# A change to a kernel

A Trainium2 kernel in raw Bass. Each change is traced through the code before it is run; then its result is given, and at the end why.

## The inputs

The reference program's inputs, by name, type and shape:

~~~text
L0_attn_x: float32 [8, 256, 256]
L0_attn_Wq: float32 [256, 2048]
L0_attn_Wk: float32 [256, 512]
L0_attn_Wv: float32 [256, 512]
L0_attn_Wo: float32 [2048, 256]
L0_ffn_Wr: float32 [8, 256]
L0_ffn_Wg: float32 [8, 176, 256]
L0_ffn_Wu: float32 [8, 176, 256]
L0_ffn_Wd: float32 [8, 256, 176]
L0_ffn_Wsg: float32 [352, 256]
L0_ffn_Wsu: float32 [352, 256]
L0_ffn_Wsd: float32 [256, 352]
L0_c: float32 [8, 256]
L0_wmod: float32 [256, 1536]
L1_attn_wq_codes: float32 [256, 2048]
L1_attn_wq_scales: float32 [8, 2048]
L1_attn_bq: float32 [2048]
L1_attn_wk_codes: float32 [256, 2048]
L1_attn_wk_scales: float32 [8, 2048]
L1_attn_bk: float32 [2048]
L1_attn_wv_codes: float32 [256, 2048]
L1_attn_wv_scales: float32 [8, 2048]
L1_attn_bv: float32 [2048]
L1_attn_wo_codes: float32 [2048, 256]
L1_attn_wo_scales: float32 [64, 256]
L1_attn_bo: float32 [256]
L1_ffn_router_w: float32 [8, 256]
L1_ffn_down_w: float32 [8, 16, 256]
L1_ffn_up_w: float32 [8, 256, 16]
L1_c: float32 [8, 256]
L1_wmod: float32 [256, 1536]
~~~

## The kernel

This version passes the check below. Parts that the changes do not touch are left out, as marked.

~~~python
from contextlib import ExitStack
import concourse.bass as bass
from concourse import mybir
from concourse.alu_op_type import AluOpType as ALU
F32 = mybir.dt.float32
F32R = mybir.dt.float32r
U32 = mybir.dt.uint32
ACT = mybir.ActivationFunctionType
AX = mybir.AxisListType
P = 128
B, S, D = 8, 256, 256
TOK = 2 * S
NP = B // 2
NT = TOK // P
NC = D // P
# ... lines 16 to 28 left out
SA, CA, GA, SB, CB, GB = range(6)
PASSES = ((1, 0), (0, 1), (0, 0))
PIECE = 512
# ... lines 32 to 50 left out
class NormSems:
    def __init__(self, sem, name, residual=True, norm=True):
        self.residual = residual
        if residual:
            self.scaled = sem(name + "_branch_scaled")
            self.back = sem(name + "_branch_turned")
            self.x_new = sem(name + "_x_new")
        if not norm:
            return
        self.mod = sem(name + "_mod_copied")
# ... lines 61 to 64 left out
        self.xhat = sem(name + "_xhat")
# ... lines 66 to 70 left out
def scale_branch(act, s, p, y_of, gate, bias, ys, batches=2):
    for c in range(NC):
        for b in range(batches):
            kw = {} if bias is None else {"bias": bias[:, c, b:b + 1]}
            act.activation(ys[:, c, b * S:(b + 1) * S], y_of(c, b), ACT.Identity,
                           scale=gate[:, c, b:b + 1], **kw).then_inc(s.scaled, 1)
# ... lines 77 to 82 left out
def turn_branch(pe, s, p, ys, ident, banks):
    pe.wait_ge(s.scaled, p * 4 + 4)
    for half in range(2):
        turn_half(pe, s, half, ys, ident, banks[half])
def add_half(dve, s, p, half, x, bank):
    dve.wait_ge(s.back, p * 2 + (half + 1))
    xs = x[:, 2 * half:2 * half + 2, :].rearrange("p t d -> p (t d)")
    dve.tensor_tensor(xs, xs, bank[:, :], ALU.add).then_inc(s.x_new, 1)
def add_branch(dve, s, p, x, banks):
    for half in range(2):
        add_half(dve, s, p, half, x, banks[half])
def norm_stats(dve, s, p, x, tmp):
    if s.residual:
        hold(dve, s.x_new, p * 2 + 2, s.passed)
    for t in range(NT):
        dve.bn_stats(tmp.stats[:, t, :], x[:, t, :]).then_inc(s.stats, 1)
    hold(dve, s.stats, p * 4 + 4, s.passed)
    for t in range(NT):
        dve.bn_aggr(tmp.mv[:, t, :], tmp.stats[:, t, :]).then_inc(s.aggr, 1)
    dve.wait_ge(s.aggr, p * 4 + 4)
    dve.tensor_scalar(tmp.var[:, :], tmp.mv[:, :, 1], EPS, None, ALU.add).then_inc(s.var, 1)
# ... lines 104 to 106 left out
def norm_scale(dve, s, p, x, tmp):
    dve.wait_ge(s.rstd, p + 1)
    for t in range(NT):
        dve.tensor_scalar(tmp.xhat[:, t, :], x[:, t, :], tmp.mv[:, t, 0:1], tmp.rstd[:, t:t + 1],
                          ALU.subtract, ALU.mult).then_inc(s.xhat, 1)
def norm_dve(dve, s, p, x, tmp):
    norm_stats(dve, s, p, x, tmp)
    norm_scale(dve, s, p, x, tmp)
def turn_chunk(pe, s, c, tmp, ident, bank):
    for t in range(NT):
        mm = pe.transpose(bank[:, t * P:(t + 1) * P], tmp.xhat[:, t, c * P:(c + 1) * P], ident[:, :])
    mm.then_inc(s.turned, 1)
def turn_norm(pe, s, p, tmp, ident, banks):
    pe.wait_ge(s.xhat, p * 4 + 4)
    for c in range(NC):
        turn_chunk(pe, s, c, tmp, ident, banks[c])
def modulate_chunk(act, s, p, c, shift, scale1, tmp, bank):
    act.wait_ge(s.turned, p * 2 + (c + 1))
    for b in range(2):
        act.activation(tmp.h[:, c, b * S:(b + 1) * S], bank[:, b * S:(b + 1) * S],
                       ACT.Identity, bias=shift[:, c, b:b + 1],
                       scale=scale1[:, c, b:b + 1]).then_inc(s.h, 1)
def modulate(act, s, p, shift, scale1, tmp, banks):
    for c in range(NC):
        modulate_chunk(act, s, p, c, shift, scale1, tmp, banks[c])
def split_chunk(dve, s, p, c, tmp, hT):
    hold(dve, s.h, p * 4 + (2 * c + 2), s.passed)
    dve.tensor_copy(hT[:, 0, c, :], tmp.h[:, c, :]).then_inc(s.hi, 1)
# ... lines 135 to 137 left out
def split_h(dve, s, p, tmp, hT):
    for c in range(NC):
        split_chunk(dve, s, p, c, tmp, hT)
def copy_mod(dve, s, p, mod, cur):
    dve.tensor_copy(cur[:, :, :], mod[:, :, bass.ds(p * 2, 2)]).then_inc(s.mod, 1)
# ... lines 143 to 148 left out
        self.xhat = sb("xhat", [P, NT, D])
        self.h = sb("h_full", [P, NC, TOK])
def kinds(cur, kind):
    return cur[:, kind * NC:(kind + 1) * NC, :]
# ... lines 153 to 235 left out
def ge(eng, sem, value):
    if not isinstance(value, int) or value > 0:
        eng.wait_ge(sem, value)
def hold(eng, sem, value, passed):
    eng.wait_ge(sem, value)
    eng.sem_inc(passed)
def turns(pair):
    return (pair + 1) % 2 if isinstance(pair, int) else pair - 1
def other(pair):
    return pair % 2 if isinstance(pair, int) else pair * -1 + 2
def has(pair, by):
    return not isinstance(pair, int) or 0 <= pair + by < NP
def over_pairs(eng, group, body):
    body(group, 0)
    with eng.Fori(1, NP - 1) as p:
        body(group, p)
    body(group, NP - 1)
# ... lines 253 to 259 left out
class Attention:
    def __init__(self, nc, ctx, held, layer, nq, nk, vcols, score_cols):
        def sb(n, shape, dt=F32):
            return ctx.enter_context(nc.sbuf_tensor(f"a{layer}_{n}", shape, dt))
        def sem(n):
            held.append(nc.alloc_semaphore(f"a{layer}_{n}"))
            return held[-1]
# ... lines 267 to 286 left out
        self.sb, self.sem = sb, sem
# ... lines 288 to 411 left out
def attention0(nc, held, wbuf, h_dram, w_dram, yacc, bank, const):
# ... lines 413 to 417 left out
    b_q, b_k, b_s, b_t, b_o, b_y = bank[0], bank[1], bank[2:4], bank[4], bank[5], bank[6:8]
# ... lines 419 to 424 left out
    with ExitStack() as ctx:
        a = Attention(nc, ctx, held, 0, HG, 2, HD, cols)
        hT = a.sb("hT", [P, 2, NC, TOK], F32R)
# ... lines 428 to 434 left out
        def _(sp):
# ... lines 436 to 448 left out
        def _(pe):
# ... lines 450 to 483 left out
            def body(group, pair):
# ... lines 485 to 524 left out
        def _(act):
# ... lines 526 to 541 left out
            def body(group, pair):
# ... lines 543 to 579 left out
        def _(dve):
# ... lines 581 to 587 left out
            def turn_hi(turn, dst, reader):
                ge(dve, a.s_mm, reader)
# ... lines 590 to 598 left out
            def k_hi(group, pair, buf):
                step = step_of(group, pair)
                turn_hi(k_turn(step), a.kT[:, buf, 0, :], (step - 1) * HG * 2)
            def body(group, pair):
                step = step_of(group, pair)
                nxt, prev = after(group, pair), before(group, pair)
                for h in range(HG):
# ... lines 606 to 615 left out
                    if h == 2 and nxt is not None:
                        k_hi(*nxt, other(pair))
# ... lines 618 to 638 left out
                    if h == 1 and prev is not None:
                        a.take_sums(dve, step_of(*prev), *prev, yacc, b_y)
                    a.probs_lo(dve, n, 1, b_t, cols)
            k_direct(0, 0)
            k_hi(0, 0, turns(0))
# ... lines 644 to 650 left out
            for group in range(NG):
                over_pairs(dve, group, body)
            a.out_lo(dve, slot_of(last_slot), HG - 1, b_o, None)
            a.take_sums(dve, NG * NP - 1, NG - 1, NP - 1, yacc, b_y)
        @block.gpsimd
        def _(pool):
            def rotate(turn, sin, dst):
                pool.wait_ge(rot_half, turn * 2 + 2)
                for i in range(2):
                    half = turned[:, i * S:(i + 1) * S]
# ... lines 661 to 664 left out
                ge(pool, rot_lo, turn)
# ... lines 666 to 672 left out
            def k(group, pair, buf):
                rotate(k_turn(step_of(group, pair)), const.sin_k, a.kT[:, buf, :, :])
            def body(group, pair):
                nxt = after(group, pair)
                q((group, pair, 3))
                if nxt is not None:
                    k(*nxt, other(pair))
                    for h in range(3):
                        q((*nxt, h))
            k(0, 0, turns(0))
            for h in range(3):
                q((0, 0, h))
            for group in range(NG):
                over_pairs(pool, group, body)
def attention1(nc, held, wbuf, hT2, hv, h_dram, w_dram, yacc, bank, const):
# ... lines 688 to 692 left out
    b_qk, b_s, b_t, b_o, b_y = bank[0:2], bank[2:4], bank[4], bank[5], bank[6:8]
# ... lines 694 to 698 left out
    with ExitStack() as ctx:
        a = Attention(nc, ctx, held, 1, 2, 2, HG * HD, cols)
        buf = (a.qT, a.kT)
# ... lines 702 to 706 left out
        def _(sp):
# ... lines 708 to 711 left out
            for it in range(NG * NP):
                if it:
                    sp.wait_ge(a.h_loaded, it * 16)
                ge(sp, a.k_mm, (it - 1) * HG)
                sp.dma_start(hT2[:, turns(it % NP), :, :, :].bitcast(F32).rearrange("p a c t -> p (a c t)"),
                             h_dram[it % NP]).then_inc(a.h_loaded, 16)
                ge(sp, a.v_mm, it * NT)
# ... lines 719 to 721 left out
                if it % NP == 1 and group < NG:
                    ge(sp, a.o_mm, (group - 1) * NP * HG)
                    weights(group)
        @block.tensor
        def _(pe):
            def qk(where, i, turn):
# ... lines 728 to 734 left out
                else:
                    ge(pe, lo_done[i], slot_of(where))
                w_of = (wts.q, wts.k)[i]
                split_matmuls(pe, b_qk[i][:, :],
                              [(lambda hl, c=c: w_of(wbuf[group % 2], hl, c, h),
                                lambda hl, c=c: hT2[:, turn, hl, c, :]) for c in range(NC)]
# ... lines 741 to 765 left out
            def out(where):
                group, pair, h = where
                a.project_out(pe, slot_of(where), h, step_of(group, pair), wts, wbuf[group % 2], b_y)
            def body(group, pair):
                for h in range(HG):
                    n = slot_of((group, pair, h))
                    fetch, head = ahead(group, pair, h, 2), ahead(group, pair, h, 1)
                    last, last2 = back(group, pair, h, 1), back(group, pair, h, 2)
                    turn = turns(pair) if h < 2 else other(pair)
                    if head is not None:
                        scores(head, 0)
                    if fetch is not None:
                        qk(fetch, Q, turn)
                    if last is not None:
                        pv(last)
                    a.turn_probs(pe, n, h, 0, t_parts, b_t, const.ident)
                    if fetch is not None:
                        qk(fetch, K, turn)
                    if head is not None:
                        scores(head, 1)
                    if h == 0:
                        v(group, pair, 0)
                        v(group, pair, 1)
                    if last2 is not None:
                        out(last2)
                    if h == 0:
                        v(group, pair, 2)
                        v(group, pair, 3)
                    a.turn_probs(pe, n, h, 1, t_parts, b_t, const.ident)
            for h in range(2):
                qk((0, 0, h), Q, turns(0))
                qk((0, 0, h), K, turns(0))
            for b in range(2):
                scores(first, b)
            for group in range(NG):
                over_pairs(pe, group, body)
# ... lines 802 to 805 left out
        def _(act):
            def qk(where, i):
                n = slot_of(where)
                act.wait_ge(mm_done[i], n + 1)
                ge(act, a.s_mm, n * 2 - 2)
                act.activation(buf[i][:, where[2] % 2, 0, :], b_qk[i][:, :], ACT.Identity,
                               bias=bias(i, where)).then_inc(hi_done[i], 1)
            def v(step, t):
                act.wait_ge(a.v_mm, step * NT + (t + 1))
                ge(act, a.pv_mm, step * HG * 2)
# ... lines 816 to 818 left out
            def body(group, pair):
                step = step_of(group, pair)
                for h in range(HG):
                    n = slot_of((group, pair, h))
                    fetch, head, last = ahead(group, pair, h, 2), ahead(group, pair, h, 1), back(group, pair, h, 1)
                    if head is not None:
                        exponentials(head, 0)
                    if fetch is not None:
                        qk(fetch, Q)
                    if last is not None:
                        a.out_hi(act, slot_of(last), last[2], b_o, bias(2, last))
                    a.probs_hi(act, n, 0, b_t, cols)
                    if fetch is not None:
                        qk(fetch, K)
                    if head is not None:
                        exponentials(head, 1)
                    if h == 0:
                        for t in range(NT):
                            v(step, t)
                    a.probs_hi(act, n, 1, b_t, cols)
# ... lines 839 to 843 left out
            for group in range(NG):
                over_pairs(act, group, body)
            a.out_hi(act, slot_of(final), HG - 1, b_o, bias(2, final))
        @block.vector
        def _(dve):
            def qk(where, i):
                dve.wait_ge(hi_done[i], slot_of(where) + 1)
                dst = buf[i][:, where[2] % 2, :, :]
# ... lines 852 to 858 left out
            def body(group, pair):
                step = step_of(group, pair)
                for h in range(HG):
                    n = slot_of((group, pair, h))
                    fetch, head, last = ahead(group, pair, h, 2), ahead(group, pair, h, 1), back(group, pair, h, 1)
                    if head is not None:
                        a.maxima(dve, slot_of(head), 0, s_parts, b_s)
                    for b in range(2):
                        a.inverses(dve, n, h, b)
                        a.normalize_dve(dve, n, h, b, s_parts)
                    if fetch is not None:
                        qk(fetch, Q)
                    if last is not None:
                        a.out_lo(dve, slot_of(last), last[2], b_o, bias(2, last))
                    a.probs_lo(dve, n, 0, b_t, cols)
                    if head is not None:
                        a.maxima(dve, slot_of(head), 1, s_parts, b_s)
                    if fetch is not None:
                        qk(fetch, K)
                    if h == 0:
                        for t in range(NT):
                            v(step, t)
                    if h == 1 and before(group, pair) is not None:
                        prev = before(group, pair)
                        a.take_sums(dve, step_of(*prev), *prev, yacc, b_y)
                    a.probs_lo(dve, n, 1, b_t, cols)
# ... lines 885 to 889 left out
            for group in range(NG):
                over_pairs(dve, group, body)
            a.out_lo(dve, slot_of(final), HG - 1, b_o, bias(2, final))
            a.take_sums(dve, NG * NP - 1, NG - 1, NP - 1, yacc, b_y)
STAGES = 3
def piece0(ins, group, i):
# ... lines 896 to 898 left out
    if i == 2:
        return [(at, D, w.rearrange("(c p) n -> p c n", p=P)[:, :, group * HD:(group + 1) * HD])
                for at, w in ((0, wk), (D, wv))]
    h = group * HG + (i - 3) * 2
    return [(0, PIECE, wo[h * HD:(h + 2) * HD, :].rearrange("(h p) n -> p h n", p=P))]
def start(nc, held, ins, persistent, x_all, h_dram, w_dram, bank):
    rb_gu, rb_d, dd, wr, mod, gbo, const = (persistent[k] for k in
                                            ("gu", "down", "small", "routers", "mod", "gbo", "const"))
    with ExitStack() as ctx:
        def sb(n, shape, dt=F32):
            return ctx.enter_context(nc.sbuf_tensor("s_" + n, shape, dt))
        def sem(n):
            held.append(nc.alloc_semaphore("s_" + n))
            return held[-1]
        c_rows = sb("c_rows", [B, 2, D])
        c_silu = sb("c_silu", [B, 2, D])
        c_T = sb("c_T", [P, 2 * NC * B])
        wmod = sb("wmod", [P, NC, 6 * D])
        rows = sb("rows", [3 * HEADS + NC, P])
        r_rows = sb("r_rows", [E, 2, D])
        raw_g = sb("raw_g", [P, NR, D])
        raw_u = sb("raw_u", [P, NR, D])
        raw_d = sb("raw_d", [P, NC, NR * P])
        raw_s = sb("raw_s", [P, 2, NSH, D])
        raw_sd = sb("raw_sd", [P, NC, FS])
        raw_small = sb("raw_small", [P, D])
# ... lines 925 to 930 left out
        hT = sb("hT", [P, 2, NC, TOK], F32R)
        cur = sb("cur", [P, 6 * NC, 2])
        tmp = NormTiles(lambda n, s: sb(n, s))
# ... lines 934 to 948 left out
        SOURCES = [2 if i == 2 else 1 for _, i in PIECES]
        block = ctx.enter_context(nc.Block())
        @block.sync
        def _(sp):
# ... lines 953 to 958 left out
            for i, k in enumerate(("bq", "bk", "bv", "bo")):
# ... lines 960 to 1009 left out
        def _(pe):
# ... lines 1011 to 1066 left out
            with pe.Fori(0, NP) as p:
                turn_norm(pe, n_, p, tmp, const.ident, bank[5:7])
        def weight_parts(n):
# ... lines 1070 to 1074 left out
            if n < 2 * NJ:
                j, w = n - NJ, width(n - NJ)
                return src[0:w, 0:D], [rb_d[0:w, hl, j, :] for hl in range(2)]
            return src[:, :], [dd[:, hl, :] for hl in range(2)]
        @block.scalar
        def _(act):
# ... lines 1081 to 1087 left out
            for n in range(NJ + NJ + 1):
                act.wait_ge(s_wT, n + 1)
                src, (hi, _) = weight_parts(n)
# ... lines 1091 to 1096 left out
            with act.Fori(0, NP) as p:
                modulate(act, n_, p, kinds(cur, SA), kinds(cur, CA), tmp, bank[5:7])
                act.wait_ge(n_.lo, p * 2 + 2)
                act.dma_start(h_dram[p], hT[:, :, :, :].bitcast(F32).rearrange("p a c t -> p (a c t)")
# ... lines 1101 to 1103 left out
        def _(dve):
# ... lines 1105 to 1118 left out
            dve.tensor_copy(mod[:, :, :, :].rearrange("p l k b -> p (l k b)"),
# ... lines 1120 to 1122 left out
            for c_kind, g_kind in ((CA, GA), (CB, GB)):
                scale = mod[:, :, c_kind * NC:(c_kind + 1) * NC, :]
                gate = mod[:, :, g_kind * NC:(g_kind + 1) * NC, :]
# ... lines 1126 to 1139 left out
            for c in range(NC):
                ga1 = mod[:, 1, GA * NC + c, :]
                ins_ = dve.tensor_scalar(gbo[:, c, :], ga1, const.biasT[:, 3 * HEADS + c:3 * HEADS + c + 1],
# ... lines 1143 to 1149 left out
            with dve.Fori(0, NP) as p:
                copy_mod(dve, n_, p, mod[:, 0], cur)
                x = x_all[:, bass.ds(p * NT, NT), :]
                norm_dve(dve, n_, p, x, tmp)
                ge(dve, s_hout, p * 16)
                split_h(dve, n_, p, tmp, hT)
        @block.gpsimd
        def _(pool):
# ... lines 1158 to 1162 left out
            with pool.Fori(0, NP) as p:
                norm_pool(pool, n_, p, tmp, const.minus_half)
def piece1(ins, group, i):
    if i < 6:
        w, c = "qkv"[i // 2], i % 2
        codes, scales = ins[f"L1_attn_w{w}_codes"], ins[f"L1_attn_w{w}_scales"]
        cols = bass.ds(group * PIECE, PIECE)
# ... lines 1170 to 1172 left out
    return ([(k * D, D, codes[bass.ds((first + k) * HD, HD), :]) for k in range(2)],
            [(k * D, D, scales[bass.ds((first + k) * 4, 4), :]) for k in range(2)])
def feed_forward0(nc, held, ins, persistent, spare, yacc, h_dram, w_dram, x_dram, bank):
    gu, down, wr, mod, const = (persistent[k] for k in ("gu", "down", "routers", "mod", "const"))
    PIECES = 8
    with ExitStack() as ctx:
        def sb(n, shape, dt=F32):
            return ctx.enter_context(nc.sbuf_tensor("f0_" + n, shape, dt))
        def sem(n):
            held.append(nc.alloc_semaphore("f0_" + n))
            return held[-1]
        x2 = sb("x", [P, 2, NT, D])
        hT2 = sb("hT", [P, 2, 2, NC, TOK], F32R)
        ys = sb("ys", [P, NC, TOK])
        cur = sb("cur", [P, 6 * NC, 2])
        cur_back = sb("cur_back", [P, 2, 6 * NC, 2])
        tmp = NormTiles(lambda n, s: sb(n, s))
        r = RouterTiles(sb)
        silu = sb("silu", [P, 2, TOK])
        prod = sb("prod", [P, 2, TOK])
        act_hl = sb("act_hl", [P, 2, 2, TOK], F32R)
# ... lines 1194 to 1196 left out
        b_g, b_u, b_w, b_r, b_y = bank[0:2], bank[2:4], bank[4], bank[5], bank[6:8]
        n1, n2 = NormSems(sem, "n1"), NormSems(sem, "n2")
        rs = RouterSems(sem, "r")
        x_in, x_out, h_out = sem("x_loaded"), sem("x_stored"), sem("h_stored")
# ... lines 1201 to 1206 left out
        p_passed, sp_passed = sem("piece_passed"), sem("sp_passed")
# ... lines 1208 to 1210 left out
        def _(sp):
# ... lines 1212 to 1215 left out
            def load_x(p, buf):
                sp.dma_start(x2[:, buf, :, :], ins["L0_attn_x"].rearrange("b s d -> (b s) d").rearrange(
                    "(g t p) d -> g p t d", p=P, t=NT)[p]).then_inc(x_in, 16)
            def store_back(p, buf):
                hold(sp, n2.x_new, p * 2 + 2, sp_passed)
                sp.dma_start(x_dram[p], x2[:, buf, :, :].rearrange("p t d -> p (t d)")).then_inc(x_out, 16)
            def store_h(p, buf):
                hold(sp, n2.lo, p * 2 + 2, sp_passed)
                sp.dma_start(h_dram[p], hT2[:, buf, :, :, :].bitcast(F32).rearrange("p a c t -> p (a c t)")
                             ).then_inc(h_out, 16)
            def body(_, p):
                for i in range(PIECES):
                    if i >= 2:
                        sp.wait_ge(p_lo, p * PIECES + i - 1)
                    code_src, scale_src = piece1(ins, p, i)
                    for at, size, src in code_src:
                        sp.dma_start(codes[:, i % 2, at:at + size], src).then_inc(p_in[i % 2], 16)
                    for at, size, src in scale_src:
                        for k in range(4):
                            sp.dma_start(scales[32 * k:32 * k + 32, i % 2, at:at + size],
                                         src[k:k + 1, :].broadcast_to([32, size])).then_inc(p_in[i % 2], 16)
                    if i:
                        store_piece(p, i - 1)
                    if i == 4 and has(p, -1):
                        store_back(p - 1, other(p))
                    if i == 5 and has(p, 1):
                        if has(p, -1):
                            hold(sp, x_out, p * 16, sp_passed)
                            hold(sp, n2.xhat, p * 4, sp_passed)
                        load_x(p + 1, other(p))
                store_piece(p, PIECES - 1)
                if has(p, -1):
                    store_h(p - 1, other(p))
            load_x(0, turns(0))
            over_pairs(sp, 0, body)
            store_back(NP - 1, turns(NP - 1))
            store_h(NP - 1, turns(NP - 1))
            sp.wait_ge(h_out, 16 * NP)
            sp.wait_ge(x_out, 16 * NP)
# ... lines 1255 to 1257 left out
        def _(pool):
            def body(_, p):
                loads = [0, 0]
                for i in range(PIECES):
                    loads[i % 2] += 5 if i < 6 else 10
                    hold(pool, p_in[i % 2], p * (LOADS * 16) + loads[i % 2] * 16, p_passed)
                    w, s_ = codes[:, i % 2, :], scales[:, i % 2, :]
                    if i < 2:
                        pool.tensor_scalar(s_, s_, SCALE, 1.0, ALU.mult, ALU.mult).then_inc(p_hi, 1)
                        pool.wait_ge(p_hi, p * (PIECES + 2) + 2 * i + 1)
                    ge(pool, p_out[i % 2], p * (PIECES // 2 * 16) + i // 2 * 16)
                    pool.tensor_tensor(split[:, i % 2, 0, :], w, s_, ALU.mult).then_inc(p_hi, 1)
                    pool.wait_ge(p_hi, p * (PIECES + 2) + (2 * i + 2 if i < 2 else i + 3))
                    pool.tensor_tensor(w, w, s_, ALU.mult).then_inc(p_w, 1)
                    pool.wait_ge(p_w, p * PIECES + i + 1)
                    pool.tensor_tensor(split[:, i % 2, 1, :], w, split[:, i % 2, 0, :].bitcast(F32),
                                       ALU.subtract).then_inc(p_lo, 1)
                    if i == 3 and has(p, -1):
                        norm_pool(pool, n2, p - 1, tmp, const.minus_half)
                if has(p, 1):
                    norm_pool(pool, n1, p + 1, tmp, const.minus_half)
            norm_pool(pool, n1, 0, tmp, const.minus_half)
            over_pairs(pool, 0, body)
            norm_pool(pool, n2, NP - 1, tmp, const.minus_half)
        @block.tensor
        def _(pe):
            def side(k, p):
                if has(p, -1):
                    q = p - 1
                    if k == 3:
                        pe.wait_ge(n2.scaled, q * 4 + 4)
                        turn_half(pe, n2, 0, ys, const.ident, b_r)
                    if k == 4:
                        pe.wait_ge(n2.x_new, q * 2 + 1)
                        turn_half(pe, n2, 1, ys, const.ident, b_r)
                    if k == 6:
                        pe.wait_ge(n2.xhat, q * 4 + 4)
                        turn_chunk(pe, n2, 0, tmp, const.ident, b_r)
                    if k == 7:
                        pe.wait_ge(n2.h, q * 4 + 2)
                        turn_chunk(pe, n2, 1, tmp, const.ident, b_r)
                if has(p, 1):
                    q = p + 1
                    if k == 8:
                        if has(p, -1):
                            pe.wait_ge(n2.h, p * 4)
                        pe.wait_ge(n1.scaled, q * 4 + 4)
                        turn_half(pe, n1, 0, ys, const.ident, b_r)
                    if k == 10:
                        pe.wait_ge(n1.x_new, q * 2 + 1)
                        turn_half(pe, n1, 1, ys, const.ident, b_r)
                    if k == 12:
                        pe.wait_ge(n1.xhat, q * 4 + 4)
                        turn_chunk(pe, n1, 0, tmp, const.ident, b_r)
                    if k == 13:
                        pe.wait_ge(n1.h, q * 4 + 2)
                        turn_chunk(pe, n1, 1, tmp, const.ident, b_r)
            def body(_, p):
                hT = hT2[:, turns(p), :, :, :]
                pe.wait_ge(n1.lo, p * 2 + 2)
                router_logits(pe, rs, hT, wr[:, 0], b_r)
                for k in range(NJ + 2):
                    if k < NJ:
                        j, w = CHUNKS[k], width(CHUNKS[k])
                        ge(pe, mul_done, p * NJ + (k - 1))
                        for i, bk in ((0, b_g[k % 2]), (2, b_u[k % 2])):
                            mm = split_matmuls(pe, bk[0:w, :], [
                                (lambda hl, c=c, i=i: gu[:, j, hl, i + c, 0:w], lambda hl, c=c: hT[:, hl, c, :])
                                for c in range(NC)])
                        mm.then_inc(gu_mm, 1)
                        if k == 0:
                            router_logits_turn(pe, rs, p, r, const.ident, b_w)
                        if k == NSH - 1:
                            router_turn(pe, rs, p, r, const.ident, b_r)
                        if k >= NSH:
# ... lines 1333 to 1336 left out
                            pe.matmul(b_w[:, :], const.sel_r[:, j * P:(j + 1) * P], r.wT[:, :],
                                      start=True, stop=True).then_inc(w_mm, 1)
                    if k >= 2:
                        j, w = CHUNKS[k - 2], width(CHUNKS[k - 2])
                        pe.wait_ge(a_lo, p * NJ + (k - 1))
                        if k == 2 and has(p, -1):
                            pe.wait_ge(n2.scaled, p * 4)
                        for c in range(NC):
                            for i, (a, m) in enumerate(PASSES):
                                mm = pe.matmul(b_y[c][:, :], down[0:w, a, j, c * P:(c + 1) * P],
# ... lines 1347 to 1350 left out
            turn_branch(pe, n1, 0, ys, const.ident, b_g)
            turn_norm(pe, n1, 0, tmp, const.ident, b_u)
            over_pairs(pe, 0, body)
            turn_branch(pe, n2, NP - 1, ys, const.ident, b_g)
            turn_norm(pe, n2, NP - 1, tmp, const.ident, b_u)
        @block.scalar
        def _(act):
            def back_scale(q):
                act.wait_ge(n2.mod, q * 2 + 2)
                act.wait_ge(y_mm, q * NJ + NJ)
                scale_branch(act, n2, q, lambda c, b: b_y[c][:, b * S:(b + 1) * S],
                             kinds(cur_back[:, 0], GB), None, ys)
            def front_scale(q):
                act.wait_ge(n1.mod, q + 1)
                scale_branch(act, n1, q, lambda c, b: yacc[:, c, bass.ds(q * TOK + b * S, S)],
                             kinds(cur, GA), None, ys)
            def side(k, p):
                if has(p, -1) and k in (6, 7):
                    modulate_chunk(act, n2, p - 1, k - 6, kinds(cur_back[:, 1], SA), kinds(cur_back[:, 1], CA),
                                   tmp, b_r)
                if has(p, 1):
                    if k == 7:
                        front_scale(p + 1)
                    if k in (12, 13):
                        modulate_chunk(act, n1, p + 1, k - 12, kinds(cur, SB), kinds(cur, CB), tmp, b_r)
            def body(_, p):
                if has(p, -1):
                    back_scale(p - 1)
                router_logits_copy(act, rs, p, r, b_r)
                for k in range(NJ + 1):
                    if k < NJ:
                        w = width(CHUNKS[k])
                        act.wait_ge(gu_mm, p * NJ + (k + 1))
                        act.activation(silu[0:w, k % 2, :], b_g[k % 2][0:w, :], ACT.Silu).then_inc(silu_done, 1)
                    if k:
                        w = width(CHUNKS[k - 1])
                        act.wait_ge(mul_done, p * NJ + k)
                        if k - 1 >= NSH:
                            act.wait_ge(gated, p * NR + (k - NSH))
                        ge(act, y_mm, p * NJ + (k - 2))
                        act.activation(act_hl[0:w, (k - 1) % 2, 0, :], prod[0:w, (k - 1) % 2, :],
                                       ACT.Identity).then_inc(a_hi, 1)
                    if k == 0:
                        router_exp(act, rs, p, r)
                    if k == NSH - 1:
                        router_copy(act, rs, p, r, b_r)
                    side(k, p)
            front_scale(0)
            modulate(act, n1, 0, kinds(cur, SB), kinds(cur, CB), tmp, b_u)
            over_pairs(act, 0, body)
            back_scale(NP - 1)
            modulate(act, n2, NP - 1, kinds(cur_back[:, 1], SA), kinds(cur_back[:, 1], CA), tmp, b_u)
        @block.vector
        def _(dve):
            def back_mod(q):
                for l in range(2):
                    copy_mod(dve, n2, q, mod[:, l], cur_back[:, l])
            def side(k, p):
                if has(p, -1):
                    q, x = p - 1, x2[:, other(p), :, :]
                    if k == 3:
                        add_half(dve, n2, q, 0, x, b_r)
                    if k == 4:
                        add_half(dve, n2, q, 1, x, b_r)
                        norm_stats(dve, n2, q, x, tmp)
                    if k == 5:
                        norm_scale(dve, n2, q, x, tmp)
                    if k in (7, 8):
                        split_chunk(dve, n2, q, k - 7, tmp, hT2[:, other(p), :, :, :])
                if has(p, 1):
                    q, x = p + 1, x2[:, other(p), :, :]
                    if k == 6:
                        copy_mod(dve, n1, q, mod[:, 0], cur)
                    if k == 9:
                        dve.wait_ge(x_in, q * 16 + 16)
                        add_half(dve, n1, q, 0, x, b_r)
                    if k == 10:
                        add_half(dve, n1, q, 1, x, b_r)
                        norm_stats(dve, n1, q, x, tmp)
                    if k == 11:
                        norm_scale(dve, n1, q, x, tmp)
                    if k == 13:
                        ge(dve, h_out, p * 16)
                        for c in range(NC):
                            split_chunk(dve, n1, q, c, tmp, hT2[:, other(p), :, :, :])
            def body(_, p):
                if has(p, -1):
                    back_mod(p - 1)
                router_shift(dve, rs, p, r, b_w)
                for k in range(NJ):
                    w = width(CHUNKS[k])
                    pr = prod[0:w, k % 2, :]
                    dve.wait_ge(silu_done, p * NJ + (k + 1))
                    ge(dve, a_hi, p * NJ + (k - 1))
                    dve.tensor_tensor(pr, b_u[k % 2][0:w, :], silu[0:w, k % 2, :], ALU.mult).then_inc(mul_done, 1)
                    if k == 1:
                        router_weights(dve, rs, p, r, const.iota8)
                    if k >= NSH:
                        dve.wait_ge(mul_done, p * NJ + (k + 1))
                        dve.wait_ge(w_mm, p * NR + (k - NSH + 1))
                        dve.tensor_tensor(pr, b_w[0:w, :], pr, ALU.mult).then_inc(gated, 1)
                    dve.wait_ge(a_hi, p * NJ + (k + 1))
                    dve.tensor_tensor(act_hl[0:w, k % 2, 1, :], pr, act_hl[0:w, k % 2, 0, :].bitcast(F32),
                                      ALU.subtract).then_inc(a_lo, 1)
                    side(k, p)
            copy_mod(dve, n1, 0, mod[:, 0], cur)
            dve.wait_ge(x_in, 16)
            x = x2[:, turns(0), :, :]
            add_branch(dve, n1, 0, x, b_g)
            norm_dve(dve, n1, 0, x, tmp)
            split_h(dve, n1, 0, tmp, hT2[:, turns(0), :, :, :])
            over_pairs(dve, 0, body)
            back_mod(NP - 1)
            x = x2[:, turns(NP - 1), :, :]
            add_branch(dve, n2, NP - 1, x, b_g)
            norm_dve(dve, n2, NP - 1, x, tmp)
            split_h(dve, n2, NP - 1, tmp, hT2[:, turns(NP - 1), :, :, :])
def feed_forward1(nc, held, persistent, yacc, x_dram, out, bank):
    small, wr, mod, gbo, const = (persistent[k] for k in ("small", "routers", "mod", "gbo", "const"))
    with ExitStack() as ctx:
        def sb(n, shape, dt=F32):
            return ctx.enter_context(nc.sbuf_tensor("f1_" + n, shape, dt))
# ... lines 1473 to 1503 stand in the diff
            with pool.Fori(0, NP) as p:
# ... lines 1505 to 1520 stand in the diff
                pe.wait_ge(a_lo, p + 1)
                for c in range(NC):
# ... lines 1523 to 1564 stand in the diff
        self.ident_r = sb("ident_r", [P, P], F32R)
        self.mask_r = sb("mask_r", [P, P], F32R)
        self.sel_r = sb("sel_r", [2 * E, (NR + 1) * P], F32R)
        self.cos_q, self.sin_q = sb("cos_q", [P, S]), sb("sin_q", [P, S])
        self.cos_k, self.sin_k = sb("cos_k", [P, S]), sb("sin_k", [P, S])
        self.iota8 = sb("iota8", [P, E])
        self.minus_half = sb("minus_half", [P, NT])
        self.biasT = sb("biasT", [P, 3 * HEADS + NC])
def release(nc, held):
    nc.clear_and_free_semaphores(held)
    nc.all_engine_barrier()
def program(nc, ins, out):
    def dram(name, shape):
        return nc.dram_tensor(name, shape, F32, kind="Internal").ap()
    h0_dram, h1_dram = dram("h0", [NP, P, 2 * NC * TOK]), dram("h1", [NP, P, 2 * NC * TOK])
    w0_dram, w1_dram = dram("w0", [NG, P, 5 * 2 * PIECE]), dram("w1", [NG, P, 8 * 2 * PIECE])
    x_dram = dram("x2", [NP, P, NT * D])
    with ExitStack() as ctx:
        def sb(n, shape, dt=F32):
            return ctx.enter_context(nc.sbuf_tensor(n, shape, dt))
        bank = [ctx.enter_context(nc.psum_tensor(f"bank{i}", [P, 512], F32)) for i in range(8)]
        rb = sb("ff_weights", [P, NJ * 8 * P + 2 * NJ * D], F32R)
        persistent = {
            "gu": rb[:, 0:NJ * 8 * P].rearrange("p (j a i w) -> p j a i w", j=NJ, a=2, i=4),
            "down": rb[:, NJ * 8 * P:NJ * 8 * P + 2 * NJ * D].rearrange("p (a j d) -> p a j d", a=2, j=NJ),
            "small": sb("ff1_weights", [P, 2, 4 * P], F32R),
            "routers": sb("routers", [P, 2, 2, NC * E], F32R),
            "mod": sb("mod", [P, 2, 6 * NC, B]),
            "gbo": sb("gbo", [P, NC, B]),
            "const": Constants(sb),
        }
        yacc = sb("yacc", [P, NC, NP * TOK])
        x_all = yacc[:, :, :].rearrange("p c t -> p (c t)").rearrange("p (t d) -> p t d", d=D)
        routers = persistent["routers"][:, :, :, :].rearrange("p l a (c e) -> p l a c e", c=NC)
        held = []
        start(nc, held, ins, persistent, x_all, h0_dram, w0_dram, bank)
        release(nc, held)
        persistent["routers"] = routers
        ra = sb("attn_weights", [P, 2 * 5 * 2 * PIECE], F32R)
        def pieces(t, at, n):
            return t[:, at:at + n * 2 * PIECE].rearrange("p (n a w) -> p n a w", n=n, a=2)
        const = persistent["const"]
        held = []
        attention0(nc, held, [pieces(ra, 0, 5), pieces(ra, 5 * 2 * PIECE, 5)], h0_dram, w0_dram, yacc, bank, const)
        release(nc, held)
        held = []
        feed_forward0(nc, held, ins, persistent, ra[:, 8 * 2 * PIECE:10 * 2 * PIECE], yacc, h1_dram, w1_dram, x_dram, bank)
        release(nc, held)
        held = []
        hv = ra[:, 8 * 2 * PIECE:10 * 2 * PIECE].rearrange("p (a c t) -> p a c t", a=2, c=NC)
        hT2 = rb[:, 8 * 2 * PIECE:12 * 2 * PIECE].rearrange("p (i a c t) -> p i a c t", i=2, a=2, c=NC)
        attention1(nc, held, [pieces(ra, 0, 8), pieces(rb, 0, 8)], hT2, hv, h1_dram, w1_dram, yacc, bank, const)
        release(nc, held)
        held = []
        feed_forward1(nc, held, persistent, yacc, x_dram, out, bank)
        release(nc, held)
# ... lines 1621 to 1626 left out
def tables():
# ... lines 1628 to 1631 left out
    angle = (inv_freq[:, None] * np.arange(S, dtype=f)[None, :]).astype(f)
    cos, sin = np.cos(angle).astype(f), np.sin(angle).astype(f)
    cos, sin = np.concatenate([cos, cos]), np.concatenate([-sin, sin])
    assert cos.shape == (2 * half, S)
# ... lines 1636 to 1645 left out
def kernel(**inputs):
# ... lines 1647 to 1656 left out
    out = nc.dram_tensor("out_0", (B, S, D), F32, kind="ExternalOutput").ap()
# ... lines 1658 to 1660 left out
~~~

## The check

Each version is built for the chip and then run in the instruction-level simulator with its race detector on. The run must end, and the outputs must be finite and agree with the reference within bounds. A version can fail by a data race, a semaphore race, a deadlock, NaN or inf, wrong values, a read of memory that it has not written, or a refusal by the build. The simulator fills memory that was never written with NaN and refuses most reads of bytes that still belong to an earlier tile.

## Change 1, to the kernel above

~~~diff
--- before.py
+++ after.py
@@ -1473,31 +1473,38 @@
         def sem(n):
             held.append(nc.alloc_semaphore("f1_" + n))
             return held[-1]
-        x = sb("x", [P, NT, D])
-        ys = sb("ys", [P, NC, TOK])
-        hT = sb("hT", [P, 2, NC, TOK], F32R)
-        cur = sb("cur", [P, 6 * NC, 2])
+        x2 = sb("x", [P, 2, NT, D])
+        hT2 = sb("hT", [P, 2, 2, NC, TOK], F32R)
+        ys, ys_back = sb("ys", [P, NC, TOK]), sb("ys_back", [P, NC, TOK])
+        cur, cur_back = sb("cur", [P, 6 * NC, 2]), sb("cur_back", [P, 6 * NC, 2])
         bo = sb("bo", [P, NC, 2])
         tmp = NormTiles(lambda n, s: sb(n, s))
         r = RouterTiles(sb)
         silu = sb("silu", [P, TOK])
         act_hl = sb("act_hl", [P, 2, TOK], F32R)
-        b_h, b_w, b_r, b_y = bank[4], bank[1], bank[5], bank[6:8]
+        b_turn, b_norm, b_w, b_h, b_r, b_y = bank[0:2], bank[2], bank[3], bank[4], bank[5], bank[6:8]
         n1, n2 = NormSems(sem, "n1"), NormSems(sem, "n2", norm=False)
         rs = RouterSems(sem, "r")
         x_in, x_out = sem("x_loaded"), sem("x_stored")
         d_mm, w_mm, y_mm = sem("down_mm"), sem("w_mm"), sem("y_mm")
         silu_done, gated, a_hi, a_lo = sem("silu"), sem("gated"), sem("a_hi"), sem("a_lo")
-        bo_done = sem("bo")
+        bo_done, back_mod, sp_passed = sem("bo"), sem("back_mod"), sem("sp_passed")
         block = ctx.enter_context(nc.Block())
         @block.sync
         def _(sp):
-            with sp.Fori(0, NP) as p:
-                ge(sp, x_out, p * 16)
-                sp.dma_start(x[:, :, :].rearrange("p t d -> p (t d)"), x_dram[p]).then_inc(x_in, 16)
-                sp.wait_ge(n2.x_new, p * 2 + 2)
+            def load(p, buf):
+                sp.dma_start(x2[:, buf, :, :].rearrange("p t d -> p (t d)"), x_dram[p]).then_inc(x_in, 16)
+            def body(_, p):
+                if has(p, 1):
+                    hold(sp, x_in, p * 16 + 16, sp_passed)
+                    if has(p, -1):
+                        hold(sp, x_out, p * 16, sp_passed)
+                    load(p + 1, other(p))
+                hold(sp, n2.x_new, p * 2 + 2, sp_passed)
                 sp.dma_start(out.rearrange("b s d -> (b s) d").rearrange("(g t p) d -> g p t d", p=P, t=NT)[p],
-                             x[:, :, :]).then_inc(x_out, 16)
+                             x2[:, turns(p), :, :]).then_inc(x_out, 16)
+            load(0, turns(0))
+            over_pairs(sp, 0, body)
             sp.wait_ge(x_out, 16 * NP)
         @block.gpsimd
         def _(pool):
@@ -1505,16 +1512,28 @@
                 norm_pool(pool, n1, p, tmp, const.minus_half)
         @block.tensor
         def _(pe):
-            with pe.Fori(0, NP) as p:
-                turn_branch(pe, n1, p, ys, const.ident, bank[0:2])
-                turn_norm(pe, n1, p, tmp, const.ident, bank[2:4])
+            def norm_chunk(q, c):
+                if c == 0:
+                    pe.wait_ge(n1.xhat, q * 4 + 4)
+                else:
+                    pe.wait_ge(n1.h, q * 4 + 2)
+                turn_chunk(pe, n1, c, tmp, const.ident, b_norm)
+            def body(_, p):
+                hT = hT2[:, turns(p), :, :, :]
                 pe.wait_ge(n1.lo, p * 2 + 2)
                 router_logits(pe, rs, hT, wr[:, 1], b_r)
                 split_matmuls(pe, b_h[:, :], [(lambda hl, c=c: small[:, hl, c * P:(c + 1) * P],
                                                lambda hl, c=c: hT[:, hl, c, :]) for c in range(NC)]
                               ).then_inc(d_mm, 1)
+                if has(p, 1):
+                    ge(pe, n2.x_new, p * 2)
+                    turn_branch(pe, n1, p + 1, ys, const.ident, b_turn)
                 router_logits_turn(pe, rs, p, r, const.ident, b_w)
+                if has(p, 1):
+                    norm_chunk(p + 1, 0)
                 router_turn(pe, rs, p, r, const.ident, b_r)
+                if has(p, 1):
+                    norm_chunk(p + 1, 1)
                 pe.wait_ge(rs.wT, p + 1)
                 pe.matmul(b_w[:, :], const.sel_r[:, NR * P:(NR + 1) * P], r.wT[:, :],
                           start=True, stop=True).then_inc(w_mm, 1)
@@ -1523,42 +1542,75 @@
                     mm = split_matmuls(pe, b_y[c][:, :], [(lambda hl: small[:, hl, (NC + c) * P:(NC + c + 1) * P],
                                                            lambda hl: act_hl[:, hl, :])])
                 mm.then_inc(y_mm, 1)
-                turn_branch(pe, n2, p, ys, const.ident, bank[0:2])
+                turn_branch(pe, n2, p, ys_back, const.ident, b_turn)
+            turn_branch(pe, n1, 0, ys, const.ident, b_turn)
+            norm_chunk(0, 0)
+            norm_chunk(0, 1)
+            over_pairs(pe, 0, body)
         @block.scalar
         def _(act):
-            with act.Fori(0, NP) as p:
-                act.wait_ge(n1.mod, p + 1)
-                act.wait_ge(bo_done, p + 1)
-                scale_branch(act, n1, p, lambda c, b: yacc[:, c, bass.ds(p * TOK + b * S, S)],
+            def front_scale(q):
+                act.wait_ge(n1.mod, q + 1)
+                act.wait_ge(bo_done, q + 1)
+                scale_branch(act, n1, q, lambda c, b: yacc[:, c, bass.ds(q * TOK + b * S, S)],
                              kinds(cur, GA), bo, ys)
-                modulate(act, n1, p, kinds(cur, SB), kinds(cur, CB), tmp, bank[2:4])
+            def front_modulate(q):
+                for c in range(NC):
+                    modulate_chunk(act, n1, q, c, kinds(cur, SB), kinds(cur, CB), tmp, b_norm)
+            def body(_, p):
                 router_logits_copy(act, rs, p, r, b_r)
+                if has(p, 1):
+                    front_scale(p + 1)
                 router_exp(act, rs, p, r)
                 act.wait_ge(d_mm, p + 1)
                 act.activation(silu[:, :], b_h[:, :], ACT.Silu).then_inc(silu_done, 1)
+                if has(p, 1):
+                    front_modulate(p + 1)
                 router_copy(act, rs, p, r, b_r)
                 act.wait_ge(gated, p + 1)
                 act.activation(act_hl[:, 0, :], silu[:, :], ACT.Identity).then_inc(a_hi, 1)
+                act.wait_ge(back_mod, p + 1)
                 act.wait_ge(y_mm, p + 1)
-                scale_branch(act, n2, p, lambda c, b: b_y[c][:, b * S:(b + 1) * S], kinds(cur, GB), None, ys)
+                scale_branch(act, n2, p, lambda c, b: b_y[c][:, b * S:(b + 1) * S], kinds(cur_back, GB), None,
+                             ys_back)
+            front_scale(0)
+            front_modulate(0)
+            over_pairs(act, 0, body)
         @block.vector
         def _(dve):
-            with dve.Fori(0, NP) as p:
-                copy_mod(dve, n1, p, mod[:, 1], cur)
-                dve.tensor_copy(bo[:, :, :], gbo[:, :, bass.ds(p * 2, 2)]).then_inc(bo_done, 1)
-                dve.wait_ge(x_in, p * 16 + 16)
-                add_branch(dve, n1, p, x, bank[0:2])
-                norm_dve(dve, n1, p, x, tmp)
-                split_h(dve, n1, p, tmp, hT)
+            def front_mod(q):
+                copy_mod(dve, n1, q, mod[:, 1], cur)
+                dve.tensor_copy(bo[:, :, :], gbo[:, :, bass.ds(q * 2, 2)]).then_inc(bo_done, 1)
+            def front_add(q, x):
+                dve.wait_ge(x_in, q * 16 + 16)
+                add_branch(dve, n1, q, x, b_turn)
+                norm_stats(dve, n1, q, x, tmp)
+            def body(_, p):
+                x, x_next = x2[:, turns(p), :, :], x2[:, other(p), :, :]
+                if has(p, 1):
+                    front_mod(p + 1)
+                dve.tensor_copy(cur_back[:, :, :], mod[:, 1, :, bass.ds(p * 2, 2)]).then_inc(back_mod, 1)
+                if has(p, 1):
+                    front_add(p + 1, x_next)
                 router_shift(dve, rs, p, r, b_w)
+                if has(p, 1):
+                    norm_scale(dve, n1, p + 1, x_next, tmp)
                 router_weights(dve, rs, p, r, const.iota8)
+                if has(p, 1):
+                    split_h(dve, n1, p + 1, tmp, hT2[:, other(p), :, :, :])
                 dve.wait_ge(silu_done, p + 1)
                 dve.wait_ge(w_mm, p + 1)
                 dve.tensor_tensor(silu[:, :], b_w[:, :], silu[:, :], ALU.mult).then_inc(gated, 1)
                 dve.wait_ge(a_hi, p + 1)
                 dve.tensor_tensor(act_hl[:, 1, :], silu[:, :], act_hl[:, 0, :].bitcast(F32),
                                   ALU.subtract).then_inc(a_lo, 1)
-                add_branch(dve, n2, p, x, bank[0:2])
+                add_branch(dve, n2, p, x, b_turn)
+            x = x2[:, turns(0), :, :]
+            front_mod(0)
+            front_add(0, x)
+            norm_scale(dve, n1, 0, x, tmp)
+            split_h(dve, n1, 0, tmp, hT2[:, turns(0), :, :, :])
+            over_pairs(dve, 0, body)
 class Constants:
     def __init__(self, sb):
         self.ident = sb("ident", [P, P])
~~~

### Trace

1. Hunks in diff order.
 - Tiles: `x2` and `hT2` gain a two-buffer index. `ys_back` and `cur_back` are new. `b_turn` = banks 0,1, `b_norm` = bank 2, `b_w` moves from bank 1 to bank 3, and `b_h` = 4, `b_r` = 5, `b_y` = 6,7 stay. New semaphores are `back_mod` and `sp_passed`.
 - SP: load of pair p+1 is issued before the store of pair p, over `x2`, `x_in`, `x_out`, `n2.x_new`.
 - PE: the n1 transposes of pair p+1 are placed inside body p, both norm chunks in bank 2, and the n2 transposes read `ys_back`.
 - ACT: `front_scale` and `front_modulate` of p+1 sit between the router parts of p.
 - DVE: `front_mod`, `front_add`, `norm_scale` and `split_h` of p+1 are interleaved the same way, and `cur_back` is filled.

2. Indices. NP = 4. `over_pairs` gives int 0, register p = 1,2, int 3. `turns` yields 1,0,1,0; `other` yields 0,1,0,1 (`pair * -1 + 2` is 1 at p=1, 0 at p=2). So `other(p)` equals `turns(p+1)` for p = 0,1,2. `has(3,1)` is false and `has(0,-1)` is false. The pairs prepared are 0 in the prologue and 1,2,3 in bodies 0,1,2: each once.

3. SP and `x2`. Load 0 goes to buffer 1. Body 0: `x_in` 16, load 1 into buffer 0, then `n2.x_new` 2, store 0 from buffer 1. Body 1: `x_in` 32, `x_out` 16, load 2 into buffer 1. Body 2: `x_in` 48, `x_out` 32, load 3 into buffer 0, over pair 1 whose store is complete. Body 3 stores only.
 Can two DMAs share a count? Loads never overlap, because `hold(sp, x_in, p * 16 + 16, sp_passed)` precedes the next. Stores 2 and 3 may overlap, but the only later wait is `x_out` 64, which needs every increment of both. The Trainium skill's DMA page warns about partial counts from two DMAs in flight; no partial threshold is waited on here.
 Does load p+1 overwrite x that DVE still reads? Pair p-1's last access is `add_branch(dve, n2, ...)`, whose `n2.x_new` gated store p-1, and its norm reads precede that on the same FIFO engine. Ordered.

4. Banks 0,1. Body p writes them for n1 of p+1 after `ge(pe, n2.x_new, p * 2)`. At p=1 this is 2: both halves of n2 pair 0 have been added. At p=0 the wait is skipped; the earlier user is n1 pair 0, and `n1.lo` 2 follows its adds.
 Then `turn_branch(pe, n2, p, ys_back, ...)` rewrites the banks. DVE must have finished the n1 adds of p+1. `norm_chunk(p + 1, 0)` waited for `n1.xhat` (p+1)*4+4, and `norm_scale` follows `hold(dve, s.x_new, ...)`. Ordered.

5. The last pair has no `ge(pe, n2.x_new, ...)`. Can body 3's n2 transposes overwrite bank 0 while DVE reads it for n2 pair 2? PE has passed `pe.wait_ge(a_lo, p + 1)` with value 4. That increment is on DVE's subtract in body 3, behind `add_branch(dve, n2, 2, ...)`. The Trainium skill's PSUM page gives the VectorE queue as strict FIFO, and its VectorE page has the next op start only after the pipe empties, unless that op is not held. Its stale-read warning concerns a consumer on the same engine before visibility; here the hazard is the earlier op's reads, which end before a later op's completion. Further, `add_half` itself waited on PE. Closed by `a_lo` 4.

6. Bank 2 holds both norm chunks. Chunk 1 of q waits `n1.h` q*4+2, the two activations of chunk 0. Chunk 0 of p+1 needs chunk 1 of p consumed: body p opened with `pe.wait_ge(n1.lo, p * 2 + 2)`, and the splits held `n1.h` p*4+4. At p=1: `lo` 4 implies `h` 8, so ACT has read pair 1. Clean.

7. Banks 3, 4, 5, 6, 7. Bank 3: `router_logits_turn` of p follows `a_lo` p, thus DVE's gated read of `b_w` in p-1. The later `sel_r` matmul follows `rs.wT` p+1, behind the shift and weights chain. Bank 4: `b_h` of p+1 follows `a_lo` of p, after silu. Bank 5: logits of p+1 follow `rs.wT` of p, which PE waited on. The norm chunks no longer touch bank 3 and do not touch bank 5. Banks 6,7: y of p+1 follows `n2.scaled` of p, waited in `turn_branch`. The router bodies are left out, but their mutual order on each engine is unchanged.

8. Normalisation tiles. `xhat` of p+1 is written after `split_h` of p held `h` p*4+4, which needs `turned` p*2+2, so PE has read pair p. `tmp.h` of p+1 is written by ACT after `turned` of p+1, which PE issues after `n1.lo` of p, so DVE's split reads are over. `mv` of p+1 is made in `front_add` and used after `router_shift`; nothing printed rewrites it between. `rstd`: Pool writes pair p+1 after `var` p+2, and DVE's `norm_scale` p is already behind `h` p*4+4.

9. `cur`, `bo`, `ys`. `front_mod(p+1)` opens DVE body p, and the previous DVE work waited for all `n1.h` of p, so ACT has used SB and CB as well as GA. `bo` was read by the same `front_scale`, ordered by `n1.scaled`, `n1.back` and the DVE add. ACT's `front_scale(p+1)` writes `ys` after `router_logits_copy` of p, whose logits come from PE after the transposes of pair p. It waits `mod` p+2 and `bo_done` p+2, both reached by `front_mod(p+1)`.

10. `cur_back` and `ys_back`. First write `dve.tensor_copy(cur_back[:, :, :], mod[:, 1, :, bass.ds(p * 2, 2)])`, shapes [128, 12, 2] both; ACT waits `back_mod` p+1. The rewrite in p+1 follows DVE's wait on `n2.back` p*2+2, which follows `n2.scaled`. `ys_back` of p is written after `y_mm` p+1, later on PE than n2's transposes of p-1.

11. `hT2`, `silu`, `act_hl`. `split_h(p+1)` fills buffer `other(p)`, last read by PE in body p-1. DVE waited `silu_done` p there, behind `d_mm` p, the last matmul reading it; the logits matmuls precede in PE order. `silu` of p+1 follows `y_mm` p+1, hence `a_lo`. `act_hl` of p+1 follows the same `y_mm`.

12. Is there a cycle in body p? DVE supplies `mod`, `bo_done`, `back_mod`. PE does logits and `d_mm`. ACT copies logits, then scales p+1. PE turns the branch; DVE adds and takes stats. PE turns logits (ACT's copy is done); DVE shifts, then `norm_scale`. ACT does exp, silu, then waits for chunk 0. PE turns chunk 0, waits for DVE's router weights, does `router_turn`, then chunk 1 after `h` q*4+2. ACT finishes modulation, then `router_copy`; DVE splits; PE sees `wT`, then `w_mm`; `gated`, `a_hi`, `a_lo`, `y_mm`, n2. Every wait points to earlier work. The prologue runs likewise: `front_mod(0)`, `front_scale(0)`, transposes, adds, Pool, `norm_scale`, chunk 0, chunk 1, split. Pool's four trips match four `var` increments.

13. Space and legality. Growth per partition is 4096 (`x2`) + 8192 (`hT2`) + 4096 (`ys_back`) + 96 (`cur_back`). The resulting `x2`, `hT2`, both `ys` and `silu`/`act_hl` take 8+16+8+2+4 = 38 KiB. The earlier `feed_forward0` scope has 8+16+4+4+4+8 = 44 KiB for its equivalents (`prod` included), besides its piece buffers and the same `NormTiles` and `RouterTiles`, over the same persistent tiles. So it fits. `n2` with `norm=False` is used only for `scaled`, `back`, `x_new`, which exist. No Pool or DMA operand is in PSUM.

14. Weighing: no fault was met. The riskiest new access is the final n2 transposition into banks 0,1 without an explicit `n2.x_new` wait, closed by `pe.wait_ge(a_lo, p + 1)` behind in-order DVE. Residual doubt lies in the unprinted router bodies. The forecast is a pass.

Verdict before the run: it passes the check (chance of passing: 90 in 100).

### Result

The version passed the check.

## Why change 1 passed

A near version failed with a semaphore race:

~~~text
SemaphoreRace: DVE (I-20556) waits for semaphore $128 f1_x_loaded >= 16, which can be met by SP (I-20120) (incremented it to 16) and also by SP (I-20121) (incremented it to 32): on hardware the wait may pass after either.
~~~

From that version to this one:

~~~diff
--- before.py
+++ after.py
@@ -1497,4 +1497,5 @@
             def body(_, p):
                 if has(p, 1):
+                    hold(sp, x_in, p * 16 + 16, sp_passed)
                     if has(p, -1):
                         hold(sp, x_out, p * 16, sp_passed)
~~~

The easiest place to break was the load semaphore `x_in`. With two `x2` buffers, `load(p + 1, other(p))` no longer depends on DVE being done with pair p's load: in body 0 the `x_out` hold is skipped by `has(p, -1)`, so without another wait SP would issue loads 0 and 1 back to back. Both add 16 to `f1_x_loaded`, and DVE's first `dve.wait_ge(x_in, q * 16 + 16)` waits for 16.

The line `hold(sp, x_in, p * 16 + 16, sp_passed)` prevents this: load 1 is issued only after the count is 16, load 2 after 32, load 3 after 48. Each threshold can then be met by one load only.

The near version lacks exactly that line. Its message names the pair: DVE's wait for >= 16 can be met by the SP increment to 16 and by the one to 32. The deciding rule comes from the message, and the Trainium skill's DMA page supports it: a DMA's 16 increments arrive per engine, so two DMAs in flight on one semaphore can fill a count before the earlier one has fully landed.

The other reuse, of the `x2` buffers, is kept by the `x_out` and `n2.x_new` holds.

On a chip. No chip run of this version is shown, and a pass in the simulator leaves that open.

The trace in hindsight. The forecast was right. Step 3 decided it: it quoted the `x_in` hold, stepped 16, 32, 48 and concluded that loads never overlap, which is what the near run shows to matter. The sums of step 13 recount: `x2` 8, `hT2` 16, both `ys` 8, `silu` 2 and `act_hl` 4 make 38 KiB, and the tiles listed for `feed_forward0` make 44 KiB. Steps 7 and 8 rested partly on left-out router and `norm_pool` lines; the pass settles those doubts for the simulator.

To carry over. When a load is double-buffered on one semaphore, check that the next load is ordered after the previous load's full count, or after the consumer's wait for that count, in particular on the first trip, where the buffer-reuse wait is skipped.
